# A change to a kernel

A Trainium2 kernel in raw Bass for eight cores. Each change is traced through the code before it is run; then its result is given, and at the end why.

## The inputs

The reference program's inputs, by name, type and shape, before any split over the cores:

~~~text
dense_ctx: float32 [512, 16]
ids: int32 [512, 39]
tbl_0: float32 [125000, 16]
tbl_1: float32 [1000, 16]
tbl_2: float32 [125000, 16]
tbl_3: float32 [125000, 16]
tbl_4: float32 [125000, 16]
tbl_5: float32 [125000, 16]
tbl_6: float32 [1250, 16]
tbl_7: float32 [1250, 16]
tbl_8: float32 [12500, 16]
tbl_9: float32 [1250, 16]
tbl_10: float32 [1000, 16]
tbl_11: float32 [12500, 16]
tbl_12: float32 [125000, 16]
tbl_13: float32 [125000, 16]
tbl_14: float32 [1000, 16]
tbl_15: float32 [1250, 16]
tbl_16: float32 [12500, 16]
tbl_17: float32 [1000, 16]
tbl_18: float32 [125000, 16]
tbl_19: float32 [12500, 16]
tbl_20: float32 [125000, 16]
tbl_21: float32 [125000, 16]
tbl_22: float32 [125000, 16]
tbl_23: float32 [125000, 16]
tbl_24: float32 [1000, 16]
tbl_25: float32 [125000, 16]
tbl_26: float32 [1000, 16]
tbl_27: float32 [12500, 16]
tbl_28: float32 [125000, 16]
tbl_29: float32 [12500, 16]
tbl_30: float32 [1250, 16]
tbl_31: float32 [1250, 16]
tbl_32: float32 [1000, 16]
tbl_33: float32 [1250, 16]
tbl_34: float32 [1250, 16]
tbl_35: float32 [12500, 16]
tbl_36: float32 [1250, 16]
tbl_37: float32 [12500, 16]
tbl_38: float32 [1250, 16]
W_top1: float32 [400, 512]
b_top1: float32 [512]
W_top2: float32 [512, 256]
b_top2: float32 [256]
W_top3: float32 [256, 1]
L0_rec_W0: float32 [128, 1521]
L0_rec_b0: float32 [128]
L0_rec_W1: float32 [128, 4992]
L0_rec_b1: float32 [128]
L0_rec_W2: float32 [128, 4992]
L0_rec_b2: float32 [128]
~~~

## The kernel

This version passes the check below. Parts that the changes do not touch are left out, as marked.

~~~python
from contextlib import ExitStack
import numpy as np
import concourse.bass as bass
from concourse import mybir
ALU = mybir.AluOpType
ACT = mybir.ActivationFunctionType
AX_X = mybir.AxisListType.X
F32 = mybir.dt.float32
F32R = mybir.dt.float32r
I32 = mybir.dt.int32
CORES = 8
P = 128
BANK = 512
BATCH, F, D = 512, 39, 16
H = 128
B = BATCH // CORES
TILE_B = P // D
TILES = B // TILE_B
SINGLES = 2
GATHERS = 3
GATHER_F = F // GATHERS
ROWS = TILE_B * GATHER_F
GROUP = P // F
GROUP_ROWS = GROUP * F
GROUPS = (TILES - SINGLES) // GROUP
GROUP_AT = SINGLES * GATHERS
NGATHER = GROUP_AT + GROUPS * TILE_B
UNITS = SINGLES + GROUPS
def unit_of(t):
    return t if t < SINGLES else SINGLES + (t - SINGLES) // GROUP
def tiles_of(u):
    first = u if u < SINGLES else SINGLES + (u - SINGLES) * GROUP
    return first, first + (1 if u < SINGLES else GROUP)
def gathers_of(u):
    first = u * GATHERS if u < SINGLES else GROUP_AT + (u - SINGLES) * TILE_B
    return first, first + (GATHERS if u < SINGLES else TILE_B)
NDELTA = (F + 1) // 2
PAIRS = NDELTA * F
CHUNK_DELTAS = P // F
PAIR_ROWS = CHUNK_DELTAS * F
PAIR_CHUNKS = -(-NDELTA // CHUNK_DELTAS)
PAD_PAIRS = PAIR_CHUNKS * PAIR_ROWS
QUAD_PARTS = [[(0, 2), (2, 4), (4, PAIR_CHUNKS)], [(0, 4), (4, PAIR_CHUNKS)]]
WRAPPED = F + NDELTA - 1
WRAPPED_ROWS = F + PAIR_CHUNKS * CHUNK_DELTAS - 1
JC = BANK // H
CHUNKS = -(-F // JC)
FIELDS = [list(range(c * JC, min(F, c * JC + JC))) for c in range(CHUNKS)]
VBANKS = 5
LAST_G2_BANK = (TILES * CHUNKS - VBANKS) % VBANKS
ACT_CHUNKS = [[1, 3, 5, 7, 9]] * (TILES - 1) + [[0, 2, 4, 6, 8]]
DVE_CHUNKS = [[c for c in range(CHUNKS) if c not in a] for a in ACT_CHUNKS]
NPROD = max(len(a) for a in ACT_CHUNKS)
G2_FIRST = 12
G2_FIELDS = [(0, G2_FIRST), (G2_FIRST, F + 1)]
FE = F + 1
K_TOP = 3
N1, N2 = 512, 256
M1, M2 = N1 // P, N2 // P
WIDE = 96
COL_B0, COL_B2, COL_BT1 = 0, 1, 2
COL_BT2 = COL_BT1 + M1
COL_WT3 = COL_BT2 + M2
NCOLS = COL_WT3 + M2
CONST_IDENT, CONST_TILE = 0, P
CONST_BSEL = CONST_TILE + TILE_B
CONST_JSEL = CONST_BSEL + TILE_B
CONST_FOLD = CONST_JSEL + GATHER_F
NCONST = CONST_FOLD + WIDE
X0_AT = PAIR_CHUNKS * P
SIDE_X1, SIDE_G2 = 0, P
TURN_AT = 0
FORM_AT = 4
Z1_AT = 5
PRODUCTS_AT = [0, 8] + [6] * (TILES - 2)
FINISH_AT = [0, 5, 5] + [4] * (TILES - 3)
G2_AT = 9
LAYER0_FROM = [2, 4] + [2] * (TILES - 2)
LAYER0_PARTS = [range(0, 3), range(3, 5), range(5, 7)]
SPREAD_IN = {2: 2, 4: 3}
W2_FROM = 1
W1_AHEAD = [2] * 4 + [4] * (CHUNKS - 4)
B1_AT = 4
WARM = [16, 4, 1, 0]
GATHER_STEPS = [0, 5, 5, TILE_B]
def w2_chunks(t):
    c = 2 * (t - W2_FROM)
    return (c, c + 1) if 0 <= c < CHUNKS else ()
def parts_done(t, n):
    return sum(len(QUAD_PARTS[u]) for u in range(t)) + n
def x0_done(u):
    return 2 * min(u, SINGLES) + max(u - SINGLES, 0) + 1
def dve_chunk(t, c):
    return c in DVE_CHUNKS[t]
def sums_done(t, c):
    before = sum(len(FIELDS[x]) for u in range(t) for x in DVE_CHUNKS[u])
    return before + sum(len(FIELDS[x]) for x in DVE_CHUNKS[t] if x <= c)
def muls_done(t, k):
    before = sum(len(FIELDS[x]) for u in range(t) for x in ACT_CHUNKS[u])
    return before + sum(len(FIELDS[x]) for x in ACT_CHUNKS[t][:k + 1])
def pool_chunks(t):
    return len(ACT_CHUNKS[t]) - (t == TILES - 1)
def partials_done(t, i):
    return sum(len(ACT_CHUNKS[u]) for u in range(t)) + i
def build_program():
    return bass.Bass("TRN2", target_bir_lowering=False)
def bass_dlrm(nc, table, index, consts, cols, w0, b1, w1, w2, dense, wt1_h, wt1_d, wt2_h, y):
    ctx = ExitStack()
    with ctx:
        def sb(name, shape, dt=F32):
            return ctx.enter_context(nc.sbuf_tensor(name, shape, dt))
        def sem(name):
            return ctx.enter_context(nc.semaphore(name))
        index_raw = sb("index_raw", [GROUP_ROWS, 2, NGATHER], I32)
        row_of = sb("row_of", [GROUP_ROWS, NGATHER], I32)
        const_sb = sb("const_sb", [P, NCONST])
        col_sb = sb("col_sb", [P, NCOLS])
        ident = const_sb[:, CONST_IDENT:CONST_IDENT + P]
        tile_mask = const_sb[:, CONST_TILE:CONST_TILE + TILE_B]
        sample_mask = const_sb[0:ROWS, CONST_BSEL:CONST_BSEL + TILE_B]
        parts_fold = const_sb[:, CONST_FOLD:CONST_FOLD + WIDE]
        field_select = const_sb[0:ROWS, CONST_JSEL:CONST_JSEL + GATHER_F]
        b1_row = sb("b1_row", [P, H])
        emb = sb("emb", [GROUP_ROWS, NGATHER, D])
# ... lines 125 to 130 left out
        x0_rows = nc.dram_tensor("x0_rows", (TILES - SINGLES, WRAPPED_ROWS, P), F32, kind="Internal").ap()
# ... lines 132 to 134 left out
        w_raw = sb("w_raw", [P, F * H])
        w1_hi = sb("w1_hi", [P, F * H], F32R)
        w1_lo = sb("w1_lo", [P, F * H], F32R)
        w2_parts = sb("w2_parts", [P, 2, F * H], F32R)
        x1_hi = sb("x1_hi", [P, TILES, P], F32R)
        x1_lo = sb("x1_lo", [P, TILES, P], F32R)
        acc = sb("acc", [P, 2, 2 * H])
        prod = sb("prod", [P, NPROD, JC * H])
        partial = sb("partial", [P, 2, JC * H])
        x2 = sb("x2", [P, 2, H])
        g2_parts = sb("g2_parts", [P, FE, 2, B], F32R)
        z2 = sb("z2", [P, WIDE])
        b0_x16 = sb("b0_x16", [P, 1])
        b2_x16 = sb("b2_x16", [P, 1])
        z1_raw = sb("z1_raw", [P, B])
        z1 = sb("z1", [P, WIDE])
        z3_parts = sb("z3_parts", [2 * B, 2 * H])
        z3 = sb("z3", [P, WIDE])
        dense_sb = sb("dense_sb", [D, WIDE])
        wt1 = sb("wt1", [P, K_TOP, N1])
# ... lines 155 to 159 left out
        v = ctx.enter_context(nc.psum_tensor("v", [P, VBANKS, BANK], F32))
        quad_ps = ctx.enter_context(nc.psum_tensor("quad_ps", [P, 2 * BANK], F32))
        side = ctx.enter_context(nc.psum_tensor("side", [P, BANK], F32))
        x0_ps = [v[:, VBANKS - 1, 0:F] if u == 1 else quad_ps[:, X0_AT:X0_AT + GROUP_ROWS] for u in range(UNITS)]
        def quad_part_ps(t, a, b):
            if t == 0 and a < QUAD_PARTS[0][0][1]:
                return v[0:PAIR_ROWS, 1, a * P:b * P]
            return quad_ps[0:PAIR_ROWS, a * P:b * P]
        idle_ps = v[:, 0, 0:P]
        x1_ps = [side[:, SIDE_X1:SIDE_X1 + P] if t < SINGLES else quad_ps[:, 0:P] for t in range(TILES)]
        g2_ps = [side[:, SIDE_G2:SIDE_G2 + TILE_B * FE]] * (TILES - 1) + [v[:, LAST_G2_BANK, 0:TILE_B * FE]]
        h1_ps = [quad_ps[:, (c // 2) * BANK + (c % 2) * WIDE:][:, 0:WIDE] for c in range(M1)]
        z3_parts_ps, z3_ps = v[:, (LAST_G2_BANK + 1) % VBANKS, 0:2 * H], side[:, 0:WIDE]
        h2_ps = [v[:, (LAST_G2_BANK + 2 + c) % VBANKS, 0:WIDE] for c in range(M2)]
        y_ps = v[0:1, (LAST_G2_BANK + 2 + M2) % VBANKS, 0:WIDE]
        s_index, s_const, s_cols, s_b1, s_w0 = (sem(n) for n in ("s_index", "s_const", "s_cols", "s_b1", "s_w0"))
        s_w1 = [sem(f"s_w1_{c}") for c in range(CHUNKS)]
        s_w2 = [sem(f"s_w2_{c}") for c in range(0, CHUNKS, 2)]
        s_top, s_out = sem("s_top"), sem("s_out")
        s_field = [[sem(f"s_field{u}_{n}") for n in range(GATHERS)] for u in range(SINGLES)]
        s_gathered = [sem(f"s_gathered{u}") for u in range(SINGLES, UNITS)]
# ... lines 181 to 184 left out
        s_zeros = sem("s_zeros")
        s_w0_sum = sem("s_w0_sum")
        s_w1_hi, s_w1_lo = sem("s_w1_hi"), sem("s_w1_lo")
        s_w2_hi = sem("s_w2_hi")
        s_w2_lo_pool, s_w2_lo_dve = sem("s_w2_lo_pool"), sem("s_w2_lo_dve")
        s_scaled = sem("s_scaled")
        s_emb_spread = sem("s_emb_spread")
        s_x0_ps = sem("s_x0_ps")
# ... lines 193 to 206 left out
        s_joined = sem("s_joined")
        s_x2 = sem("s_x2")
        s_g2_ps = sem("s_g2_ps")
        s_g2_hi, s_g2_lo = sem("s_g2_hi"), sem("s_g2_lo")
        s_g2_last_hi = sem("s_g2_last_hi")
        s_z2 = sem("s_z2")
        s_z1_full = sem("s_z1_full")
        s_z3_parts_ps, s_z3_parts = sem("s_z3_parts_ps"), sem("s_z3_parts")
        s_z3_ps, s_z3 = sem("s_z3_ps"), sem("s_z3")
        s_h1_ps, s_h2_ps, s_y_ps = sem("s_h1_ps"), sem("s_h2_ps"), sem("s_y_ps")
        s_h1_act, s_h1_dve, s_h2_act, s_h2_dve = (sem(n) for n in ("s_h1_act", "s_h1_dve", "s_h2_act", "s_h2_dve"))
        s_y = sem("s_y")
        def chunk_cols(c):
            return slice(FIELDS[c][0] * H, (FIELDS[c][-1] + 1) * H)
        block = ctx.enter_context(nc.Block())
        @block.sync
        def _(sp):
            sp.dma_start(index_raw[:, :, :], index).then_inc(s_index, 16)
            sp.dma_start(const_sb[:, :], consts).then_inc(s_const, 16)
            sp.dma_start(w0_raw[:, :, :], w0).then_inc(s_w0, 16)
            sp.dma_start(col_sb[:, :], cols).then_inc(s_cols, 16)
            for c in range(CHUNKS):
                if c >= W1_AHEAD[c]:
                    sp.wait_ge(s_w1[c - W1_AHEAD[c]], 16)
                if c == B1_AT:
                    sp.dma_start(b1_row[:, :], b1.broadcast_to([P, H])).then_inc(s_b1, 16)
                sp.dma_start(w_raw[:, chunk_cols(c)], w1[:, chunk_cols(c)]).then_inc(s_w1[c], 16)
            def lay_w2(c):
                a, b = FIELDS[c][0] * H, (FIELDS[c + 1][-1] + 1) * H
                sp.wait_ge(s_w1_lo, c + 2)
                sp.dma_start(w_raw[:, a:b], w2[:, a:b]).then_inc(s_w2[c // 2], 16)
            def lay_rows(t):
                u = unit_of(t)
                row = (t - tiles_of(u)[0]) * F
                g, h = gathers_of(u)
                sp.wait_ge(s_gathered[u - SINGLES], 16 * TILE_B)
                for at, n in ((0, F), (F, WRAPPED_ROWS - F)):
                    sp.dma_start(x0_rows[t - SINGLES, at:at + n, :].rearrange("j (g d) -> j g d", d=D),
                                 emb[row:row + n, g:h, :]).then_inc(s_x0_rows[t - SINGLES], 16)
            def lay_pairs(t):
                rows = x0_rows[t - SINGLES, :, :]
                sp.wait_ge(s_x0_rows[t - SINGLES], 32)
                if t - 2 >= SINGLES:
                    sp.wait_ge(s_quad_rows, t - 1 - SINGLES)
                else:
                    sp.wait_ge(s_w0_sum, 1)
                first = bass.AP(tensor=rows.tensor, offset=rows.offset, ap=[[0, CHUNK_DELTAS], [P, F], [1, P]])
                sp.dma_start(pair_first[:, t % 2, :], first).then_inc(s_pairs[t - SINGLES], 16)
                for e in range(CHUNK_DELTAS):
                    second = bass.AP(tensor=rows.tensor, offset=rows.offset + e * P,
                                     ap=[[P, F], [CHUNK_DELTAS * P, PAIR_CHUNKS], [1, P]])
                    sp.dma_start(pair_second[e * F:(e + 1) * F, t % 2, :].rearrange("j (c p) -> j c p", p=P),
                                 second).then_inc(s_pairs[t - SINGLES], 16)
            for t in range(SINGLES, TILES):
                first, end = tiles_of(unit_of(t))
                if t == first:
                    lay_rows(t)
                lay_pairs(t)
                if t == first:
                    for other in range(first + 1, end):
                        lay_rows(other)
                if 2 * (t - SINGLES) < CHUNKS:
                    lay_w2(2 * (t - SINGLES))
            sp.wait_ge(s_zeros, 1)
            sp.dma_start(dense_sb[:, 0:B], dense).then_inc(s_top, 16)
            sp.dma_start(wt1_dense[:, :], wt1_d).then_inc(s_top, 16)
            sp.dma_start(wt1[:, :, :], wt1_h).then_inc(s_top, 16)
            sp.dma_start(wt2[:, :, :], wt2_h).then_inc(s_top, 16)
            sp.wait_ge(s_y, 1)
            sp.dma_start(y, y_row[:, :]).then_inc(s_out, 16)
            sp.wait_ge(s_out, 16)
        @block.gpsimd
        def _(pool):
            def gather(u, first=0, end=None):
                a, b = gathers_of(u)
                rows = ROWS if u < SINGLES else GROUP_ROWS
                for g in range(a + first, b if end is None else a + end):
                    nc.gpsimd.indirect_dma_start(
                        emb[0:rows, g, :], None, table,
                        bass.IndirectOffsetOnAxis(row_of[0:rows, g:g + 1], 0)).then_inc(
                            s_field[u][g - a] if u < SINGLES else s_gathered[u - SINGLES], 16)
            def spread_x0(t):
                pool.wait_ge(s_x0, x0_done(t))
                pool.wait_ge(s_ready, 1)
                nc.gpsimd.tensor_tensor(
                    spread[:, t, :, 0:F], tile_mask.unsqueeze(2).broadcast_to([P, TILE_B, F]),
                    x0[:, t, 0:F].unsqueeze(1).broadcast_to([P, TILE_B, F]), ALU.mult).then_inc(s_spread, 1)
            def sum_products(t):
                into, last = partial[:, t % 2, :], pool_chunks(t) - 1
                for k in range(1, last + 1):
                    w = len(FIELDS[ACT_CHUNKS[t][k]]) * H
                    if k > 1:
                        pool.wait_ge(s_partial, partials_done(t, k - 1))
                    elif t >= 2:
                        pool.wait_ge(s_x2, t - 1)
                    pool.wait_ge(s_mul, muls_done(t, k))
                    out = prod[:, last, :] if t == TILES - 1 and k == last else into
                    nc.gpsimd.tensor_tensor(out[:, 0:w], prod[:, 0, 0:w] if k == 1 else into[:, 0:w],
                                            prod[:, k, 0:w], ALU.add).then_inc(s_partial, 1)
                if t < TILES - 1:
                    pool.wait_ge(s_partial, partials_done(t, last))
                    nc.gpsimd.tensor_tensor(into[:, 0:2 * H], into[:, 0:2 * H], into[:, 2 * H:4 * H],
                                            ALU.add).then_inc(s_partial, 1)
            def w2_low(c):
                pool.wait_ge(s_w2_hi, c + 1)
                nc.gpsimd.tensor_tensor(w2_parts[:, 1, chunk_cols(c)], w_raw[:, chunk_cols(c)],
                                        w2_parts[:, 0, chunk_cols(c)].bitcast(F32), ALU.subtract).then_inc(s_w2_lo_pool, 1)
            for one in (z1, z2, z3, dense_sb):
                nc.gpsimd.memset(one[:, B:WIDE], 0.0)
            for several in (h1, h2):
                ins = nc.gpsimd.memset(several[:, :, B:WIDE], 0.0)
            ins.then_inc(s_zeros, 1)
            pool.wait_ge(s_index, 16)
            nc.gpsimd.tensor_tensor(row_of[:, :], index_raw[:, 0, :], index_raw[:, 1, :], ALU.add).then_inc(s_row_of, 1)
            pool.wait_ge(s_row_of, 1)
            for u in range(UNITS - 1):
                gather(u)
            pool.wait_ge(s_const, 16)
            for t in range(TILES):
                if t < SINGLES:
                    spread_x0(t)
                if t < len(GATHER_STEPS) - 1:
                    gather(UNITS - 1, GATHER_STEPS[t], GATHER_STEPS[t + 1])
                if t > 0 and w2_chunks(t - 1):
                    w2_low(w2_chunks(t - 1)[0])
                sum_products(t)
        @block.scalar
        def _(act):
            def w1_high(c):
                act.wait_ge(s_w1[c], 16)
                nc.scalar.activation(w1_hi[:, chunk_cols(c)], w_raw[:, chunk_cols(c)], ACT.Copy).then_inc(s_w1_hi, 1)
            def copy_x0(u):
                a, b = tiles_of(u)
                formed = x0_ps[u][:, 0:(b - a) * F].rearrange("p (t j) -> p t j", j=F)
                act.wait_ge(s_x0_ps, u + 1)
                nc.scalar.activation(x0[:, a:b, 0:F], formed, ACT.Copy).then_inc(s_x0, 1)
                if u < SINGLES:
                    nc.scalar.activation(x0[:, a:b, F:WRAPPED], formed[:, :, 0:WRAPPED - F], ACT.Copy).then_inc(s_x0, 1)
            def spread_part(u, n):
                a, b = tiles_of(u)
                if n == 0:
                    act.wait_ge(s_ready, 1)
                    act.wait_ge(s_x0, x0_done(u))
                nc.scalar.activation(spread[:, a:b, n, 0:F], x0[:, a:b, 0:F], ACT.Copy,
                                     scale=tile_mask[:, n:n + 1]).then_inc(s_spread_group, 1)
            def copy_quad(t):
                for part, (a, b) in enumerate(QUAD_PARTS[t]):
                    act.wait_ge(s_quad_ps, parts_done(t, part + 1))
                    nc.scalar.activation(quad[:, t % 2, a * P:b * P], quad_part_ps(t, a, b), ACT.Copy).then_inc(s_quad, 1)
            def x1_high(t):
                if t == 0:
                    act.wait_ge(s_cols, 16)
                act.wait_ge(s_x1_ps, t + 1)
                nc.scalar.activation(x1_hi[:, t, :], x1_ps[t], ACT.Identity,
                                     bias=col_sb[:, COL_B0:COL_B0 + 1]).then_inc(s_x1_hi, 1)
            def products(t, c):
                k = ACT_CHUNKS[t].index(c)
                act.wait_ge(s_v, t * CHUNKS + c + 1)
                if t > 0:
                    act.wait_ge(s_partial, partials_done(t - 1, max(k, 1)))
                for x, j in enumerate(FIELDS[c]):
                    nc.scalar.activation(prod[:, k, x * H:(x + 1) * H],
                                         v[:, (t * CHUNKS + c) % VBANKS, x * H:(x + 1) * H],
                                         ACT.Copy, scale=x0[:, t, j:j + 1]).then_inc(s_mul, 1)
            def g2_high(t):
                act.wait_ge(s_g2_ps, t + 1)
                nc.scalar.activation(g2_parts[:, :, 0, t * TILE_B:(t + 1) * TILE_B],
                                     g2_ps[t].rearrange("p (b j) -> p j b", b=TILE_B), ACT.Copy).then_inc(s_g2_hi, 1)
            def w2_high(c):
                act.wait_ge(s_w2[c // 2], 16)
                nc.scalar.activation(w2_parts[:, 0, chunk_cols(c)], w_raw[:, chunk_cols(c)], ACT.Copy).then_inc(s_w2_hi, 1)
            for c in range(2):
                w1_high(c)
            copy_x0(0)
# ... lines 381 to 388 left out
            nc.scalar.mul(b0_x16[:, :], col_sb[:, COL_B0:COL_B0 + 1], float(D)).then_inc(s_scaled, 1)
            nc.scalar.mul(b2_x16[:, :], col_sb[:, COL_B2:COL_B2 + 1], float(D)).then_inc(s_scaled, 1)
            for t in range(TILES):
                for c in range(CHUNKS):
# ... lines 393 to 399 left out
                        x1_high(t + 1)
                    if not dve_chunk(t, c):
                        products(t, c)
                    if c == 8:
                        for e in w2_chunks(t):
                            w2_high(e)
                    if (t, c) == (TILES - 1, Z1_AT):
                        act.wait_ge(s_z1, TILES)
                        act.wait_ge(s_scaled, 2)
                        nc.scalar.activation(z1[:, 0:B], z1_raw[:, :], ACT.Identity,
                                             bias=b0_x16[:, 0:1]).then_inc(s_z1_full, 1)
                if t > 0:
                    g2_high(t - 1)
            act.wait_ge(s_z3_parts_ps, 1)
            nc.scalar.activation(z3_parts[:, :], z3_parts_ps, ACT.Copy).then_inc(s_z3_parts, 1)
            act.wait_ge(s_z3_ps, 1)
            nc.scalar.activation(z3[:, 0:B], z3_ps[:, 0:B], ACT.Identity, bias=b2_x16[:, 0:1]).then_inc(s_z3, 1)
            act.wait_ge(s_h1_ps, 1)
            for c in range(M1 // 2):
                nc.scalar.activation(h1[:, c, 0:B], h1_ps[c][:, 0:B], ACT.Relu,
                                     bias=col_sb[:, COL_BT1 + c:COL_BT1 + c + 1]).then_inc(s_h1_act, 1)
            act.wait_ge(s_h2_ps, 1)
            nc.scalar.activation(h2[:, 0, 0:B], h2_ps[0][:, 0:B], ACT.Relu, bias=col_sb[:, COL_BT2:COL_BT2 + 1]).then_inc(s_h2_act, 1)
            act.wait_ge(s_y_ps, 1)
            nc.scalar.activation(y_row[:, :], y_ps[:, 0:B], ACT.Copy).then_inc(s_y, 1)
        @block.vector
        def _(dve):
            def w1_low(c):
                dve.wait_ge(s_w1_hi, c + 1)
                nc.vector.tensor_tensor(w1_lo[:, chunk_cols(c)], w_raw[:, chunk_cols(c)], w1_hi[:, chunk_cols(c)].bitcast(F32),
                                        ALU.subtract).then_inc(s_w1_lo, 1)
            def spread_emb(t):
                if t == 0:
                    dve.wait_ge(s_const, 16)
                for n in range(GATHERS):
                    dve.wait_ge(s_field[t][n], 16)
                    nc.vector.tensor_tensor(
                        emb_spread[:, t, n, :, :],
                        emb[0:ROWS, t * GATHERS + n, :].unsqueeze(1).broadcast_to([ROWS, TILE_B, D]),
                        sample_mask.unsqueeze(2).broadcast_to([ROWS, TILE_B, D]), ALU.mult).then_inc(s_emb_spread, 1)
# ... lines 440 to 448 left out
            def row_products(t):
                dve.wait_ge(s_pairs[t - SINGLES], 16 * (1 + CHUNK_DELTAS))
                dve.wait_ge(s_x1_ps, t - 1)
                nc.vector.tensor_tensor(
                    quad[:, t % 2, :].rearrange("q (c p) -> q c p", p=P),
                    pair_second[:, t % 2, :].rearrange("q (c p) -> q c p", p=P),
                    pair_first[:, t % 2, :].unsqueeze(1).broadcast_to([PAIR_ROWS, PAIR_CHUNKS, P]),
                    ALU.mult).then_inc(s_quad_rows, 1)
            def x1_low(t):
                dve.wait_ge(s_x1_hi, t + 1)
                nc.vector.scalar_tensor_tensor(out=x1_lo[:, t, :], in0=x1_ps[t], scalar=col_sb[:, COL_B0:COL_B0 + 1],
                                               in1=x1_hi[:, t, :].bitcast(F32), op0=ALU.add,
                                               op1=ALU.subtract).then_inc(s_x1_lo, 1)
                nc.vector.tensor_reduce(z1_raw[:, t * TILE_B:(t + 1) * TILE_B],
                                        x1_ps[t].rearrange("p (b d) -> p b d", d=D), AX_X, ALU.add).then_inc(s_z1, 1)
            def g2_low(t):
                dve.wait_ge(s_g2_hi, t + 1)
                high = g2_parts[:, :, 0, t * TILE_B:(t + 1) * TILE_B]
                nc.vector.tensor_tensor(g2_parts[:, :, 1, t * TILE_B:(t + 1) * TILE_B],
                                        g2_ps[t].rearrange("p (b j) -> p j b", b=TILE_B), high.bitcast(F32),
                                        ALU.subtract).then_inc(s_g2_lo, 1)
            def w2_low(c):
                dve.wait_ge(s_w2_hi, c + 1)
                nc.vector.tensor_tensor(w2_parts[:, 1, chunk_cols(c)], w_raw[:, chunk_cols(c)],
                                        w2_parts[:, 0, chunk_cols(c)].bitcast(F32), ALU.subtract).then_inc(s_w2_lo_dve, 1)
            def sums(t, c):
                done = sums_done(t, c) - len(FIELDS[c])
                k = done - sums_done(t, -1)
                dve.wait_ge(s_v, t * CHUNKS + c + 1)
                if t == 0 and k == 0:
                    dve.wait_ge(s_b1, 16)
                if k == 0 and t >= 2:
                    dve.wait_ge(s_x2, t - 1)
                for x, j in enumerate(FIELDS[c]):
                    into = acc[:, t % 2, (k % 2) * H:(k % 2) * H + H]
                    term = v[:, (t * CHUNKS + c) % VBANKS, x * H:(x + 1) * H]
                    weight = x0[:, t, j:j + 1]
                    if k >= 2:
                        dve.wait_ge(s_sum, done - 1)
                    if k == 1:
                        nc.vector.tensor_scalar(into, term, weight, None, ALU.mult).then_inc(s_sum, 1)
                    else:
                        nc.vector.scalar_tensor_tensor(out=into, in0=term, scalar=weight,
                                                       in1=b1_row[:, :] if k == 0 else into,
                                                       op0=ALU.mult, op1=ALU.add).then_inc(s_sum, 1)
                    k += 1
                    done += 1
            def finish_x2(t):
                dve.wait_ge(s_sum, sums_done(t, CHUNKS))
                dve.wait_ge(s_partial, partials_done(t + 1, 0))
                nc.vector.tensor_tensor(acc[:, t % 2, :], acc[:, t % 2, :], partial[:, t % 2, 0:2 * H],
                                        ALU.add).then_inc(s_joined, 1)
                dve.wait_ge(s_joined, t + 1)
                if t >= 2:
                    dve.wait_ge(s_g2_ps, t - 1)
                nc.vector.tensor_tensor(x2[:, t % 2, :], acc[:, t % 2, 0:H], acc[:, t % 2, H:2 * H],
                                        ALU.add).then_inc(s_x2, 1)
# ... lines 506 to 508 left out
            nc.vector.tensor_copy(spread[:, :, :, F], tile_mask.unsqueeze(1).broadcast_to([P, TILES, TILE_B])).then_inc(s_ready, 1)
            dve.wait_ge(s_w0, 16)
            nc.vector.tensor_tensor(w0_sum[:, :], w0_raw[:, 0, :], w0_raw[:, 1, :], ALU.add).then_inc(s_w0_sum, 1)
            w1_low(0)
            spread_emb(0)
# ... lines 514 to 522 left out
            for t in range(TILES):
                for c in range(CHUNKS):
                    if dve_chunk(t, c):
                        sums(t, c)
                    if (t, c) == (1, 0):
                        row_products(2)
                    if c == 1 and t > 1:
                        g2_low(t - 2)
                        if w2_chunks(t - 1):
                            w2_low(w2_chunks(t - 1)[1])
                    if c == FINISH_AT[t] and t > 0:
                        finish_x2(t - 1)
                    if c == LAYER0_FROM[t] + len(LAYER0_PARTS) and t + 1 < TILES:
# ... lines 536 to 539 left out
            last = pool_chunks(t) - 1
            dve.wait_ge(s_partial, partials_done(t, last))
            dve.wait_ge(s_mul, muls_done(t, last + 1))
            dve.wait_ge(s_g2_ps, t - 1)
            nc.vector.tensor_reduce(x2[:, t % 2, :], prod[:, last:last + 2, :].rearrange("p k (x h) -> p h (k x)", x=JC),
                                    AX_X, ALU.add).then_inc(s_x2, 1)
            g2_low(TILES - 2)
            dve.wait_ge(s_g2_ps, TILES)
            for n, (a, b) in enumerate(G2_FIELDS):
                whole = g2_ps[t].rearrange("p (b j) -> p j b", b=TILE_B)[:, a:b, :]
                high, low = (g2_parts[:, a:b, e, t * TILE_B:(t + 1) * TILE_B] for e in range(2))
                nc.vector.tensor_copy(high, whole).then_inc(s_g2_last_hi, 1)
                dve.wait_ge(s_g2_last_hi, n + 1)
                nc.vector.tensor_tensor(low, whole, high.bitcast(F32), ALU.subtract).then_inc(s_g2_lo, 1)
            dve.wait_ge(s_g2_hi, TILES - 1)
            dve.wait_ge(s_g2_lo, TILES + 1)
            nc.vector.tensor_tensor(z2[:, 0:B], g2_parts[:, F, 0, :].bitcast(F32), g2_parts[:, F, 1, :].bitcast(F32),
                                    ALU.add).then_inc(s_z2, 1)
            dve.wait_ge(s_h1_ps, 2)
            for c in range(M1 // 2, M1):
                nc.vector.tensor_scalar(h1[:, c, 0:B], h1_ps[c][:, 0:B], col_sb[:, COL_BT1 + c:COL_BT1 + c + 1], 0.0,
                                        ALU.add, ALU.max).then_inc(s_h1_dve, 1)
            dve.wait_ge(s_h2_ps, 2)
            nc.vector.tensor_scalar(h2[:, 1, 0:B], h2_ps[1][:, 0:B], col_sb[:, COL_BT2 + 1:COL_BT2 + 2], 0.0,
                                    ALU.add, ALU.max).then_inc(s_h2_dve, 1)
        @block.tensor
        def _(pe):
            def form_x0(u):
                a, b = tiles_of(u)
                if u >= SINGLES:
                    pe.wait_ge(s_quad, parts_done(SINGLES, 0))
                    pe.wait_ge(s_x0, x0_done(u) - 1)
                if u < SINGLES:
                    for n in range(GATHERS):
                        pe.wait_ge(s_emb_spread, u * GATHERS + n + 1)
                        ins = nc.tensor.matmul(x0_ps[u][:, n * GATHER_F:(n + 1) * GATHER_F],
                                               emb_spread[:, u, n, :, :].rearrange("r b d -> r (b d)"), field_select,
                                               start=True, stop=True)
                else:
                    g, h = gathers_of(u)
                    pe.wait_ge(s_gathered[u - SINGLES], 16 * TILE_B)
                    ins = nc.tensor.transpose(x0_ps[u], emb[:, g:h, :].rearrange("r g d -> r (g d)"),
                                              ident[0:GROUP_ROWS, 0:GROUP_ROWS])
                ins.then_inc(s_x0_ps, 1)
# ... lines 584 to 593 left out
            def layer0(t, chunks):
                if t == 0:
                    pe.wait_ge(s_w0_sum, 1)
                elif chunks[0] == 0:
                    if t == SINGLES:
                        pe.wait_ge(s_quad, parts_done(SINGLES, 0))
                    else:
                        pe.wait_ge(s_z1, t)
                for c in chunks:
                    if t < SINGLES:
                        pe.wait_ge(s_quad, parts_done(t, [c < b for a, b in QUAD_PARTS[t]].index(True) + 1))
                    else:
                        pe.wait_ge(s_quad_rows, t - SINGLES + 1)
                    ins = nc.tensor.matmul(x1_ps[t], w0_sum[:, c * H:(c + 1) * H], quad[:, t % 2, c * P:(c + 1) * P],
                                           start=(c == 0), stop=(c == PAIR_CHUNKS - 1))
                if chunks[-1] == PAIR_CHUNKS - 1:
                    ins.then_inc(s_x1_ps, 1)
            def layer1(t, c):
# ... lines 612 to 627 left out
                if c == 0:
                    pe.wait_ge(s_x1_lo, t + 1)
                nc.tensor.matmul(out, x1_lo[:, t, :], w1_hi[:, chunk_cols(c)], start=False, stop=True).then_inc(s_v, 1)
            def form_g2(t, terms=()):
                if t < SINGLES:
                    pe.wait_ge(s_spread, t + 1)
                else:
                    pe.wait_ge(s_spread_group, TILE_B * (unit_of(t) - SINGLES + 1))
                if t == 0:
                    pe.wait_ge(s_z1, SINGLES)
                elif t < TILES - 1:
                    pe.wait_ge(s_g2_lo, t)
                over = spread[:, t, :, :].rearrange("p b j -> p (b j)")
                for n, (term, added) in enumerate(terms):
                    pe.wait_ge(s_sum, added)
                    nc.tensor.matmul(g2_ps[t], term, over, start=(n == 0), stop=False)
                pe.wait_ge(s_x2, t + 1)
                nc.tensor.matmul(g2_ps[t], x2[:, t % 2, :], over, start=not terms, stop=True).then_inc(s_g2_ps, 1)
            def keep_warm(n):
                for _ in range(n):
                    nc.tensor.matmul(idle_ps, ident, ident, start=True, stop=True)
            pe.wait_ge(s_const, 16)
# ... lines 650 to 657 left out
            for t in range(TILES):
                for c in range(CHUNKS):
# ... lines 660 to 663 left out
                        layer0(t + 1, LAYER0_PARTS[c - LAYER0_FROM[t]])
                    if c == FORM_AT and t + 2 < TILES and tiles_of(unit_of(t + 2))[0] == t + 2:
                        form_x0(unit_of(t + 2))
                    if c == G2_AT and t > 0:
                        form_g2(t - 1)
            def add_z2(chunks):
                for c in chunks:
                    nc.tensor.matmul(h1_ps[c], wt1[:, 1, c * P:(c + 1) * P], z2[:, :], start=False, stop=False,
                                     skip_group_check=True)
            pe.wait_ge(s_zeros, 1)
            pe.wait_ge(s_z1_full, 1)
            pe.wait_ge(s_top, 64)
            for c in range(M1):
                nc.tensor.matmul(h1_ps[c], wt1[:, 0, c * P:(c + 1) * P], z1[:, :], start=(c % 2 == 0), stop=False,
                                 skip_group_check=True)
            t, added = TILES - 1, sums_done(TILES - 1, CHUNKS)
            halves = [(added - sums_done(t, -1)) % 2, (added - sums_done(t, -1) + 1) % 2]
            form_g2(t, terms=[(acc[:, t % 2, h * H:(h + 1) * H], added - 1 + n) for n, h in enumerate(halves)])
            for c in range(M1):
                nc.tensor.matmul(h1_ps[c], wt1_dense[:, c * P:(c + 1) * P], dense_sb[:, :], start=False, stop=False,
                                 skip_group_check=True)
            pe.wait_ge(s_mul, muls_done(TILES - 1, CHUNKS))
            pe.wait_ge(s_w2_lo_pool, CHUNKS // 2)
            pe.wait_ge(s_w2_lo_dve, CHUNKS // 2)
            for j in range(F):
                if j in (0, G2_FIRST):
                    pe.wait_ge(s_g2_lo, TILES + (j > 0))
                ins = nc.tensor.matmul(z3_parts_ps, g2_parts[:, j, :, :].rearrange("k e b -> k (e b)"),
                                       w2_parts[:, :, j * H:(j + 1) * H], start=(j == 0), stop=(j == F - 1))
            ins.then_inc(s_z3_parts_ps, 1)
            pe.wait_ge(s_z2, 1)
            add_z2(range(M1 // 2))
            pe.wait_ge(s_z3_parts, 1)
            for part in range(2):
                ins = nc.tensor.matmul(z3_ps, z3_parts[:, part * H:(part + 1) * H], parts_fold, start=(part == 0),
                                       stop=(part == 1))
            ins.then_inc(s_z3_ps, 1)
            add_z2(range(M1 // 2, M1))
            pe.wait_ge(s_z3, 1)
            for c in range(M1):
                ins = nc.tensor.matmul(h1_ps[c], wt1[:, 2, c * P:(c + 1) * P], z3[:, :], start=False, stop=True,
                                       skip_group_check=True)
                if c % 2 == 1:
                    ins.then_inc(s_h1_ps, 1)
            for c in range(M2):
                for k in range(M1):
# ... lines 710 to 713 left out
                    ins = nc.tensor.matmul(h2_ps[c], wt2[:, k, c * P:(c + 1) * P], h1[:, k, :], start=(k == 0),
                                           stop=(k == M1 - 1))
                ins.then_inc(s_h2_ps, 1)
            for k in range(M2):
                pe.wait_ge(s_h2_dve if k else s_h2_act, 1)
                ins = nc.tensor.matmul(y_ps, col_sb[:, COL_WT3 + k:COL_WT3 + k + 1], h2[:, k, :], start=(k == 0),
                                       stop=(k == M2 - 1))
            ins.then_inc(s_y_ps, 1)
def constants():
    out = np.zeros((P, NCONST), np.float32)
    out[:, CONST_IDENT:CONST_IDENT + P] = np.eye(P, dtype=np.float32)
    for p in range(P):
        out[p, CONST_TILE + p // D] = 1.0
        out[p, CONST_FOLD + p % B] = 1.0
    for r in range(ROWS):
        out[r, CONST_BSEL + r // GATHER_F] = 1.0
        out[r, CONST_JSEL + r % GATHER_F] = 1.0
    return out
def gather_layout(fields):
    out = np.zeros((GROUP_ROWS, NGATHER), fields.dtype)
    singles = fields[:SINGLES * TILE_B].reshape(SINGLES, TILE_B, GATHERS, GATHER_F)
    out[:ROWS, :GROUP_AT] = singles.transpose(1, 3, 0, 2).reshape(ROWS, GROUP_AT)
    groups = fields[SINGLES * TILE_B:].reshape(GROUPS, GROUP, TILE_B, F)
    out[:, GROUP_AT:] = groups.transpose(1, 3, 0, 2).reshape(GROUP_ROWS, GROUPS * TILE_B)
    return out
def pair_layout(w):
    rows = np.zeros((PAD_PAIRS, H), np.float32)
    for q in range(PAIRS):
        delta, j = divmod(q, F)
        rows[q] = w[:, j, (j + delta) % F]
    return rows.reshape(PAIR_CHUNKS, PAIR_ROWS, H).transpose(1, 0, 2).reshape(PAIR_ROWS, PAIR_CHUNKS * H)
def columns(a):
    return np.asarray(a).reshape(-1, P).T
def kernel(**inputs):
# ... lines 748 to 750 left out
    def given(name, each):
        each = [np.ascontiguousarray(a) for a in each]
        for c in range(CORES):
            maps[c][f"in_{name}_dram"] = each[c % len(each)]
        return nc.dram_tensor(f"in_{name}_dram", each[0].shape, mybir.dt.from_np(each[0].dtype), kind="ExternalInput").ap()
# ... lines 756 to 767 left out
    w2 = np.asarray(inputs["L0_rec_W2"]).reshape(H, F, H).transpose(2, 1, 0).reshape(H, F * H)
# ... lines 769 to 772 left out
    y = nc.dram_tensor("out_y_dram", (1, B), F32, kind="ExternalOutput").ap()
# ... lines 774 to 782 left out
~~~

## The check

Each version is built for the chip and then run in the instruction-level simulator with its race detector on. The run must end, and the outputs must be finite and agree with the reference within bounds. A version can fail by a data race, a semaphore race, a deadlock, NaN or inf, wrong values, a read of memory that it has not written, or a refusal by the build. The simulator fills memory that was never written with NaN and refuses most reads of bytes that still belong to an earlier tile.

## Change 1, to the kernel above

~~~diff
--- before.py
+++ after.py
@@ -58,6 +58,10 @@
 N1, N2 = 512, 256
 M1, M2 = N1 // P, N2 // P
 WIDE = 96
+QUARTER = 32
+QUARTERS = P // QUARTER
+HALF_B = QUARTER
+HALF_T = HALF_B // TILE_B
 COL_B0, COL_B2, COL_BT1 = 0, 1, 2
 COL_BT2 = COL_BT1 + M1
 COL_WT3 = COL_BT2 + M2
@@ -66,7 +70,7 @@
 CONST_BSEL = CONST_TILE + TILE_B
 CONST_JSEL = CONST_BSEL + TILE_B
 CONST_FOLD = CONST_JSEL + GATHER_F
-NCONST = CONST_FOLD + WIDE
+NCONST = CONST_FOLD + HALF_B
 X0_AT = PAIR_CHUNKS * P
 SIDE_X1, SIDE_G2 = 0, P
 TURN_AT = 0
@@ -78,14 +82,12 @@
 LAYER0_FROM = [2, 4] + [2] * (TILES - 2)
 LAYER0_PARTS = [range(0, 3), range(3, 5), range(5, 7)]
 SPREAD_IN = {2: 2, 4: 3}
-W2_FROM = 1
+Z3_TILE = 6
+Z3_STEPS = [0, 4, 8, 12, 16, 20, 24, 28, 32, 36, F]
 W1_AHEAD = [2] * 4 + [4] * (CHUNKS - 4)
 B1_AT = 4
 WARM = [16, 4, 1, 0]
 GATHER_STEPS = [0, 5, 5, TILE_B]
-def w2_chunks(t):
-    c = 2 * (t - W2_FROM)
-    return (c, c + 1) if 0 <= c < CHUNKS else ()
 def parts_done(t, n):
     return sum(len(QUAD_PARTS[u]) for u in range(t)) + n
 def x0_done(u):
@@ -118,7 +120,7 @@
         ident = const_sb[:, CONST_IDENT:CONST_IDENT + P]
         tile_mask = const_sb[:, CONST_TILE:CONST_TILE + TILE_B]
         sample_mask = const_sb[0:ROWS, CONST_BSEL:CONST_BSEL + TILE_B]
-        parts_fold = const_sb[:, CONST_FOLD:CONST_FOLD + WIDE]
+        parts_fold = const_sb[:, CONST_FOLD:CONST_FOLD + HALF_B]
         field_select = const_sb[0:ROWS, CONST_JSEL:CONST_JSEL + GATHER_F]
         b1_row = sb("b1_row", [P, H])
         emb = sb("emb", [GROUP_ROWS, NGATHER, D])
@@ -135,20 +137,21 @@
         w_raw = sb("w_raw", [P, F * H])
         w1_hi = sb("w1_hi", [P, F * H], F32R)
         w1_lo = sb("w1_lo", [P, F * H], F32R)
-        w2_parts = sb("w2_parts", [P, 2, F * H], F32R)
+        w2_sb = sb("w2_sb", [P, F * H])
         x1_hi = sb("x1_hi", [P, TILES, P], F32R)
         x1_lo = sb("x1_lo", [P, TILES, P], F32R)
         acc = sb("acc", [P, 2, 2 * H])
         prod = sb("prod", [P, NPROD, JC * H])
         partial = sb("partial", [P, 2, JC * H])
         x2 = sb("x2", [P, 2, H])
-        g2_parts = sb("g2_parts", [P, FE, 2, B], F32R)
-        z2 = sb("z2", [P, WIDE])
+        g2_flat = sb("g2_flat", [P, F * B + WIDE])
+        g2_sb = g2_flat[:, 0:FE * B].rearrange("p (j b) -> p j b", b=B)
+        z2 = g2_flat[:, F * B:F * B + WIDE]
         b0_x16 = sb("b0_x16", [P, 1])
         b2_x16 = sb("b2_x16", [P, 1])
         z1_raw = sb("z1_raw", [P, B])
         z1 = sb("z1", [P, WIDE])
-        z3_parts = sb("z3_parts", [2 * B, 2 * H])
+        z3_parts = sb("z3_parts", [P, 2, H])
         z3 = sb("z3", [P, WIDE])
         dense_sb = sb("dense_sb", [D, WIDE])
         wt1 = sb("wt1", [P, K_TOP, N1])
@@ -169,12 +172,13 @@
         x1_ps = [side[:, SIDE_X1:SIDE_X1 + P] if t < SINGLES else quad_ps[:, 0:P] for t in range(TILES)]
         g2_ps = [side[:, SIDE_G2:SIDE_G2 + TILE_B * FE]] * (TILES - 1) + [v[:, LAST_G2_BANK, 0:TILE_B * FE]]
         h1_ps = [quad_ps[:, (c // 2) * BANK + (c % 2) * WIDE:][:, 0:WIDE] for c in range(M1)]
-        z3_parts_ps, z3_ps = v[:, (LAST_G2_BANK + 1) % VBANKS, 0:2 * H], side[:, 0:WIDE]
+        z3_parts_ps = [quad_ps[:, BANK:BANK + H], v[:, (LAST_G2_BANK + 1) % VBANKS, 0:H]]
+        z3_ps = [quad_ps[:, BANK + H:BANK + H + HALF_B], side[:, 0:HALF_B]]
         h2_ps = [v[:, (LAST_G2_BANK + 2 + c) % VBANKS, 0:WIDE] for c in range(M2)]
         y_ps = v[0:1, (LAST_G2_BANK + 2 + M2) % VBANKS, 0:WIDE]
         s_index, s_const, s_cols, s_b1, s_w0 = (sem(n) for n in ("s_index", "s_const", "s_cols", "s_b1", "s_w0"))
         s_w1 = [sem(f"s_w1_{c}") for c in range(CHUNKS)]
-        s_w2 = [sem(f"s_w2_{c}") for c in range(0, CHUNKS, 2)]
+        s_w2 = sem("s_w2")
         s_top, s_out = sem("s_top"), sem("s_out")
         s_field = [[sem(f"s_field{u}_{n}") for n in range(GATHERS)] for u in range(SINGLES)]
         s_gathered = [sem(f"s_gathered{u}") for u in range(SINGLES, UNITS)]
@@ -185,8 +189,6 @@
         s_zeros = sem("s_zeros")
         s_w0_sum = sem("s_w0_sum")
         s_w1_hi, s_w1_lo = sem("s_w1_hi"), sem("s_w1_lo")
-        s_w2_hi = sem("s_w2_hi")
-        s_w2_lo_pool, s_w2_lo_dve = sem("s_w2_lo_pool"), sem("s_w2_lo_dve")
         s_scaled = sem("s_scaled")
         s_emb_spread = sem("s_emb_spread")
         s_x0_ps = sem("s_x0_ps")
@@ -207,9 +209,8 @@
         s_joined = sem("s_joined")
         s_x2 = sem("s_x2")
         s_g2_ps = sem("s_g2_ps")
-        s_g2_hi, s_g2_lo = sem("s_g2_hi"), sem("s_g2_lo")
-        s_g2_last_hi = sem("s_g2_last_hi")
-        s_z2 = sem("s_z2")
+        s_g2 = sem("s_g2")
+        s_g2_last = sem("s_g2_last")
         s_z1_full = sem("s_z1_full")
         s_z3_parts_ps, s_z3_parts = sem("s_z3_parts_ps"), sem("s_z3_parts")
         s_z3_ps, s_z3 = sem("s_z3_ps"), sem("s_z3")
@@ -233,8 +234,7 @@
                 sp.dma_start(w_raw[:, chunk_cols(c)], w1[:, chunk_cols(c)]).then_inc(s_w1[c], 16)
             def lay_w2(c):
                 a, b = FIELDS[c][0] * H, (FIELDS[c + 1][-1] + 1) * H
-                sp.wait_ge(s_w1_lo, c + 2)
-                sp.dma_start(w_raw[:, a:b], w2[:, a:b]).then_inc(s_w2[c // 2], 16)
+                sp.dma_start(w2_sb[:, a:b], w2[:, a:b]).then_inc(s_w2, 16)
             def lay_rows(t):
                 u = unit_of(t)
                 row = (t - tiles_of(u)[0]) * F
@@ -307,10 +307,6 @@
                     pool.wait_ge(s_partial, partials_done(t, last))
                     nc.gpsimd.tensor_tensor(into[:, 0:2 * H], into[:, 0:2 * H], into[:, 2 * H:4 * H],
                                             ALU.add).then_inc(s_partial, 1)
-            def w2_low(c):
-                pool.wait_ge(s_w2_hi, c + 1)
-                nc.gpsimd.tensor_tensor(w2_parts[:, 1, chunk_cols(c)], w_raw[:, chunk_cols(c)],
-                                        w2_parts[:, 0, chunk_cols(c)].bitcast(F32), ALU.subtract).then_inc(s_w2_lo_pool, 1)
             for one in (z1, z2, z3, dense_sb):
                 nc.gpsimd.memset(one[:, B:WIDE], 0.0)
             for several in (h1, h2):
@@ -327,8 +323,6 @@
                     spread_x0(t)
                 if t < len(GATHER_STEPS) - 1:
                     gather(UNITS - 1, GATHER_STEPS[t], GATHER_STEPS[t + 1])
-                if t > 0 and w2_chunks(t - 1):
-                    w2_low(w2_chunks(t - 1)[0])
                 sum_products(t)
         @block.scalar
         def _(act):
@@ -368,13 +362,17 @@
                     nc.scalar.activation(prod[:, k, x * H:(x + 1) * H],
                                          v[:, (t * CHUNKS + c) % VBANKS, x * H:(x + 1) * H],
                                          ACT.Copy, scale=x0[:, t, j:j + 1]).then_inc(s_mul, 1)
-            def g2_high(t):
+            def g2_out(t):
                 act.wait_ge(s_g2_ps, t + 1)
-                nc.scalar.activation(g2_parts[:, :, 0, t * TILE_B:(t + 1) * TILE_B],
-                                     g2_ps[t].rearrange("p (b j) -> p j b", b=TILE_B), ACT.Copy).then_inc(s_g2_hi, 1)
-            def w2_high(c):
-                act.wait_ge(s_w2[c // 2], 16)
-                nc.scalar.activation(w2_parts[:, 0, chunk_cols(c)], w_raw[:, chunk_cols(c)], ACT.Copy).then_inc(s_w2_hi, 1)
+                nc.scalar.activation(g2_sb[:, :, t * TILE_B:(t + 1) * TILE_B],
+                                     g2_ps[t].rearrange("p (b j) -> p j b", b=TILE_B), ACT.Copy).then_inc(s_g2, 1)
+            def z3_out(half):
+                act.wait_ge(s_z3_parts_ps, half + 1)
+                nc.scalar.activation(z3_parts[:, half, :], z3_parts_ps[half], ACT.Copy).then_inc(s_z3_parts, 1)
+            def z3_full(half):
+                act.wait_ge(s_z3_ps, half + 1)
+                nc.scalar.activation(z3[:, half * HALF_B:(half + 1) * HALF_B], z3_ps[half], ACT.Identity,
+                                     bias=b2_x16[:, 0:1]).then_inc(s_z3, 1)
             for c in range(2):
                 w1_high(c)
             copy_x0(0)
@@ -400,20 +398,19 @@
                         x1_high(t + 1)
                     if not dve_chunk(t, c):
                         products(t, c)
-                    if c == 8:
-                        for e in w2_chunks(t):
-                            w2_high(e)
+                    if (t, c) == (Z3_TILE + 1, 1):
+                        z3_out(0)
+                    if (t, c) == (Z3_TILE + 1, 7):
+                        z3_full(0)
                     if (t, c) == (TILES - 1, Z1_AT):
                         act.wait_ge(s_z1, TILES)
                         act.wait_ge(s_scaled, 2)
                         nc.scalar.activation(z1[:, 0:B], z1_raw[:, :], ACT.Identity,
                                              bias=b0_x16[:, 0:1]).then_inc(s_z1_full, 1)
                 if t > 0:
-                    g2_high(t - 1)
-            act.wait_ge(s_z3_parts_ps, 1)
-            nc.scalar.activation(z3_parts[:, :], z3_parts_ps, ACT.Copy).then_inc(s_z3_parts, 1)
-            act.wait_ge(s_z3_ps, 1)
-            nc.scalar.activation(z3[:, 0:B], z3_ps[:, 0:B], ACT.Identity, bias=b2_x16[:, 0:1]).then_inc(s_z3, 1)
+                    g2_out(t - 1)
+            z3_out(1)
+            z3_full(1)
             act.wait_ge(s_h1_ps, 1)
             for c in range(M1 // 2):
                 nc.scalar.activation(h1[:, c, 0:B], h1_ps[c][:, 0:B], ACT.Relu,
@@ -461,16 +458,6 @@
                                                op1=ALU.subtract).then_inc(s_x1_lo, 1)
                 nc.vector.tensor_reduce(z1_raw[:, t * TILE_B:(t + 1) * TILE_B],
                                         x1_ps[t].rearrange("p (b d) -> p b d", d=D), AX_X, ALU.add).then_inc(s_z1, 1)
-            def g2_low(t):
-                dve.wait_ge(s_g2_hi, t + 1)
-                high = g2_parts[:, :, 0, t * TILE_B:(t + 1) * TILE_B]
-                nc.vector.tensor_tensor(g2_parts[:, :, 1, t * TILE_B:(t + 1) * TILE_B],
-                                        g2_ps[t].rearrange("p (b j) -> p j b", b=TILE_B), high.bitcast(F32),
-                                        ALU.subtract).then_inc(s_g2_lo, 1)
-            def w2_low(c):
-                dve.wait_ge(s_w2_hi, c + 1)
-                nc.vector.tensor_tensor(w2_parts[:, 1, chunk_cols(c)], w_raw[:, chunk_cols(c)],
-                                        w2_parts[:, 0, chunk_cols(c)].bitcast(F32), ALU.subtract).then_inc(s_w2_lo_dve, 1)
             def sums(t, c):
                 done = sums_done(t, c) - len(FIELDS[c])
                 k = done - sums_done(t, -1)
@@ -526,10 +513,6 @@
                         sums(t, c)
                     if (t, c) == (1, 0):
                         row_products(2)
-                    if c == 1 and t > 1:
-                        g2_low(t - 2)
-                        if w2_chunks(t - 1):
-                            w2_low(w2_chunks(t - 1)[1])
                     if c == FINISH_AT[t] and t > 0:
                         finish_x2(t - 1)
                     if c == LAYER0_FROM[t] + len(LAYER0_PARTS) and t + 1 < TILES:
@@ -543,18 +526,10 @@
             dve.wait_ge(s_g2_ps, t - 1)
             nc.vector.tensor_reduce(x2[:, t % 2, :], prod[:, last:last + 2, :].rearrange("p k (x h) -> p h (k x)", x=JC),
                                     AX_X, ALU.add).then_inc(s_x2, 1)
-            g2_low(TILES - 2)
             dve.wait_ge(s_g2_ps, TILES)
             for n, (a, b) in enumerate(G2_FIELDS):
-                whole = g2_ps[t].rearrange("p (b j) -> p j b", b=TILE_B)[:, a:b, :]
-                high, low = (g2_parts[:, a:b, e, t * TILE_B:(t + 1) * TILE_B] for e in range(2))
-                nc.vector.tensor_copy(high, whole).then_inc(s_g2_last_hi, 1)
-                dve.wait_ge(s_g2_last_hi, n + 1)
-                nc.vector.tensor_tensor(low, whole, high.bitcast(F32), ALU.subtract).then_inc(s_g2_lo, 1)
-            dve.wait_ge(s_g2_hi, TILES - 1)
-            dve.wait_ge(s_g2_lo, TILES + 1)
-            nc.vector.tensor_tensor(z2[:, 0:B], g2_parts[:, F, 0, :].bitcast(F32), g2_parts[:, F, 1, :].bitcast(F32),
-                                    ALU.add).then_inc(s_z2, 1)
+                nc.vector.tensor_copy(g2_sb[:, a:b, t * TILE_B:(t + 1) * TILE_B],
+                                      g2_ps[t].rearrange("p (b j) -> p j b", b=TILE_B)[:, a:b, :]).then_inc(s_g2_last, 1)
             dve.wait_ge(s_h1_ps, 2)
             for c in range(M1 // 2, M1):
                 nc.vector.tensor_scalar(h1[:, c, 0:B], h1_ps[c][:, 0:B], col_sb[:, COL_BT1 + c:COL_BT1 + c + 1], 0.0,
@@ -636,13 +611,24 @@
                 if t == 0:
                     pe.wait_ge(s_z1, SINGLES)
                 elif t < TILES - 1:
-                    pe.wait_ge(s_g2_lo, t)
+                    pe.wait_ge(s_g2, t)
                 over = spread[:, t, :, :].rearrange("p b j -> p (b j)")
                 for n, (term, added) in enumerate(terms):
                     pe.wait_ge(s_sum, added)
                     nc.tensor.matmul(g2_ps[t], term, over, start=(n == 0), stop=False)
                 pe.wait_ge(s_x2, t + 1)
                 nc.tensor.matmul(g2_ps[t], x2[:, t % 2, :], over, start=not terms, stop=True).then_inc(s_g2_ps, 1)
+            def z3_terms(half, fields):
+                for j in fields:
+                    q = j % QUARTERS
+                    ins = nc.tensor.matmul(z3_parts_ps[half][q * QUARTER:(q + 1) * QUARTER, :],
+                                           g2_sb[:, j, half * HALF_B:(half + 1) * HALF_B], w2_sb[:, j * H:(j + 1) * H],
+                                           start=(j < QUARTERS), stop=(j >= F - QUARTERS))
+                if fields[-1] == F - 1:
+                    ins.then_inc(s_z3_parts_ps, 1)
+            def fold_z3(half):
+                pe.wait_ge(s_z3_parts, half + 1)
+                nc.tensor.matmul(z3_ps[half], z3_parts[:, half, :], parts_fold, start=True, stop=True).then_inc(s_z3_ps, 1)
             def keep_warm(n):
                 for _ in range(n):
                     nc.tensor.matmul(idle_ps, ident, ident, start=True, stop=True)
@@ -664,6 +650,13 @@
                         layer0(t + 1, LAYER0_PARTS[c - LAYER0_FROM[t]])
                     if c == FORM_AT and t + 2 < TILES and tiles_of(unit_of(t + 2))[0] == t + 2:
                         form_x0(unit_of(t + 2))
+                    if t == Z3_TILE:
+                        if c == 0:
+                            pe.wait_ge(s_w2, 16 * (CHUNKS // 2))
+                            pe.wait_ge(s_g2, HALF_T)
+                        z3_terms(0, range(Z3_STEPS[c], Z3_STEPS[c + 1]))
+                    if (t, c) == (Z3_TILE + 1, 5):
+                        fold_z3(0)
                     if c == G2_AT and t > 0:
                         form_g2(t - 1)
             def add_z2(chunks):
@@ -673,6 +666,7 @@
             pe.wait_ge(s_zeros, 1)
             pe.wait_ge(s_z1_full, 1)
             pe.wait_ge(s_top, 64)
+            pe.wait_ge(s_z3, 1)
             for c in range(M1):
                 nc.tensor.matmul(h1_ps[c], wt1[:, 0, c * P:(c + 1) * P], z1[:, :], start=(c % 2 == 0), stop=False,
                                  skip_group_check=True)
@@ -683,23 +677,14 @@
                 nc.tensor.matmul(h1_ps[c], wt1_dense[:, c * P:(c + 1) * P], dense_sb[:, :], start=False, stop=False,
                                  skip_group_check=True)
             pe.wait_ge(s_mul, muls_done(TILES - 1, CHUNKS))
-            pe.wait_ge(s_w2_lo_pool, CHUNKS // 2)
-            pe.wait_ge(s_w2_lo_dve, CHUNKS // 2)
-            for j in range(F):
-                if j in (0, G2_FIRST):
-                    pe.wait_ge(s_g2_lo, TILES + (j > 0))
-                ins = nc.tensor.matmul(z3_parts_ps, g2_parts[:, j, :, :].rearrange("k e b -> k (e b)"),
-                                       w2_parts[:, :, j * H:(j + 1) * H], start=(j == 0), stop=(j == F - 1))
-            ins.then_inc(s_z3_parts_ps, 1)
-            pe.wait_ge(s_z2, 1)
+            pe.wait_ge(s_g2, TILES - 1)
+            for n, (a, b) in enumerate(G2_FIELDS):
+                pe.wait_ge(s_g2_last, n + 1)
+                z3_terms(1, range(a, min(b, F)))
             add_z2(range(M1 // 2))
-            pe.wait_ge(s_z3_parts, 1)
-            for part in range(2):
-                ins = nc.tensor.matmul(z3_ps, z3_parts[:, part * H:(part + 1) * H], parts_fold, start=(part == 0),
-                                       stop=(part == 1))
-            ins.then_inc(s_z3_ps, 1)
+            fold_z3(1)
             add_z2(range(M1 // 2, M1))
-            pe.wait_ge(s_z3, 1)
+            pe.wait_ge(s_z3, 2)
             for c in range(M1):
                 ins = nc.tensor.matmul(h1_ps[c], wt1[:, 2, c * P:(c + 1) * P], z3[:, :], start=False, stop=True,
                                        skip_group_check=True)
@@ -724,7 +709,7 @@
     out[:, CONST_IDENT:CONST_IDENT + P] = np.eye(P, dtype=np.float32)
     for p in range(P):
         out[p, CONST_TILE + p // D] = 1.0
-        out[p, CONST_FOLD + p % B] = 1.0
+        out[p, CONST_FOLD + p % HALF_B] = 1.0
     for r in range(ROWS):
         out[r, CONST_BSEL + r // GATHER_F] = 1.0
         out[r, CONST_JSEL + r % GATHER_F] = 1.0
~~~

### Trace

1. Hunks in order.
- Constants: `QUARTER` 32, `QUARTERS` 4, `HALF_B` 32, `HALF_T` 4. `NCONST` shrinks. `Z3_TILE` is 6 and `Z3_STEPS` has 11 entries. `w2_chunks` goes.
- SBUF: `w2_sb` replaces `w2_parts`. `g2_flat`, with views `g2_sb` and `z2`, replaces `g2_parts` and the old `z2`. `z3_parts` becomes [128, 2, 128].
- PSUM: `z3_parts_ps` is quad_ps 512:640 and a `v` bank. `z3_ps` is quad_ps 640:672 and side 0:32.
- Semaphores: one `s_w2`, plus `s_g2` and `s_g2_last`. The hi, lo and `s_z2` ones go.
- sync: `lay_w2` writes `w2_sb` without a wait.
- gpsimd: `w2_low` goes.
- scalar: `g2_out`, `z3_out`, `z3_full`; half 0 is handled inside tile 7.
- vector: `g2_low`, `w2_low` and the z2 sum go; the last g2 is plain copies.
- tensor: `z3_terms`, `fold_z3`, a new `s_z3` wait, a rewritten tail.
- `constants()`: fold by `p % HALF_B`.

2. Sizes. B=64, TILE_B=8, TILES=8, CHUNKS=10, F=39, FE=40. `w2_sb` takes 19968 bytes where `w2_parts` took 39936, and `g2_flat` 10368 where `g2_parts` took 20480. `z3_parts` stays at 1024. SBUF shrinks. `g2_sb` covers columns 0:2560 and `z2` covers 2496:2592. Field 39 therefore sits at 2496:2560, the first 64 columns of `z2`, and `z2[:, B:WIDE]` is 2560:2592, zeroed on Pool and outside `g2_sb`.

3. Is all of `w2_sb` written before PE reads it? On sync `2 * (t - SINGLES) < CHUNKS` holds for t=2..6, giving c=0,2,4,6,8. The column ranges are fields 0–7, 8–15, 16–23, 24–31, 32–38. Five DMAs add 80 to `s_w2`, and PE waits for `16 * (CHUNKS // 2)` = 80, the full total. The Trainium skill's DMA page warns that partial counts on a shared semaphore prove nothing; 80 cannot be reached without every increment. The dropped `s_w1_lo` wait protected `w_raw`, which w2 no longer touches.

4. Can that wait lock up? The fifth DMA follows `lay_pairs(6)`, which needs `s_quad_rows` >= 3, so row_products(2..4). Those need `s_x1_ps` only up to 3, long before PE's tile 6. `lay_pairs(7)` comes after the DMA. The `s_g2` >= 4 wait needs `g2_out(3)`, at the end of ACT's tile 4, fed by form_g2(3) at PE (4, 9). No cycle.

5. First half, PE tile 6. c=0 handles j=0..3, c=5 handles 20..23, c=9 handles 36..38. Each j writes partitions 32q with q=j%4. K=128, M=32, N=128, all F32. Starts are j=0,1,2,3, one per quadrant; stops are j=35,36,37,38, on q=3,0,1,2, one each. Does a start in one quadrant clear another's partial sum? The Trainium skill's PSUM page says a zero region is one bank by the quadrants written, and groups in different quadrants are independent. Output starts 0/32/64/96 are the legal column tiles, and different column tiles may write one bank together. The increment falls on j=38, and since matmuls complete in program order that covers all four quadrants.

6. Bank 1 of quad_ps at tile 6: who else is there? X0_AT=896, so unit 3's x0 (896:1013) is in this bank and `copy_x0(3)` reads it on ACT. form_x0(3) is issued at t=3, since tile 5 opens that unit. Could its read still run at PE (6, 0)? `SPREAD_IN` gives unit 3 to tile 4, and `spread_part` with n=0 waits `s_x0` at `x0_done(3)`, so the copy is complete there. The call site is left out. Independently, tile-5 products and sums read `x0[:, 5]`, and reuse of `v` banks in tile 5 needs those. `g2_out(3)` comes after tile 4's work on the in-order ACT queue. `x1_ps` for t>=2 is 0:128, in bank 0, so layer0(7) and its readers do not share the bank. No conflict remains.

7. Does PE's read of `g2_sb[:, j, 0:32]` overlap ACT's later writes? Tiles 0..3 fill columns 0:32, ordered by `s_g2` >= 4. g2_out(4) writes 32:40 of each field, g2_out(5) 40:48, interleaved with the reads but disjoint in bytes. Nothing has to order them.

8. Fold of half 0. ACT (7, 1): `z3_out(0)` waits `s_z3_parts_ps` 1, met at PE (6, 9). PE (7, 5): `fold_z3(0)` waits `s_z3_parts` 1, then writes 640:672 with start=True. That clears bits in the bank, not data, and the partial sums have already been read. ACT (7, 7): `z3_full(0)` waits `s_z3_ps` 1. PE needs nothing from ACT beyond chunk 7 to reach its (7, 5), so the three waits chain forward. `b2_x16` is ready because (7, 5) on ACT already waited `s_scaled` 2.

9. Fold arithmetic: `parts_fold[p, p % 32]`=1, lhsT [128, 128], rhs [128, 32], so out[h, b] sums the four quadrants. `z3` receives 0:32 and later 32:64; Pool zeroes 64:96. The shapes agree.

10. h1 reuse. `h1_ps[2]` is 512:608 and `h1_ps[3]` 608:704, on top of both half-0 areas. PE waits `s_z3` 1 before the first h1 matmul, and z3_full(0) comes after z3_out(0) on ACT. Bank 0's readers are covered by `s_z1_full`, which follows `s_z1` = 8.

11. Second half. LAST_G2_BANK=(80-5)%5=0, so `z3_parts_ps[1]` is `v` bank 1, used by chunks 1 and 6 of tile 7. Chunk 6 belongs to ACT and is covered by `s_mul`; chunk 1 belongs to DVE and is covered by form_g2's `s_sum` terms, the last of which waits for all sums. DVE copies g2 from bank 0 meanwhile, a different bank. `s_g2` >= 7 covers tiles 4..6, and `s_g2_last` 1 and 2 cover fields 0–11 and 12–39. Ranges are 0..11 and 12..38; the increment comes at 38.

12. `fold_z3(1)` writes side 0:32. Its bank's last reader is g2_out(6), inside `s_g2` >= 7. ACT then reads side while add_z2 writes quad_ps. The z2 matmuls need field 39, included in `s_g2_last` 2, plus `s_zeros`. The final wait `s_z3` 2 covers both halves.

13. Removed waits. form_g2 now waits `s_g2` >= t for the side bank, whose only reader is ACT, so DVE needs no place in it. For t=7 the output is in `v`. DVE's dropped `s_g2_hi` waits guarded only `g2_low`; finish_x2 and sums keep `s_g2_ps`, `s_x2` and `s_sum`. Pool's dropped wait guarded only `w2_low`. The printed code has no remaining reader of the deleted names.

14. Weighing. No fault was found. The riskiest new access is the tile-6 write into quad_ps bank 1, closed by `pe.wait_ge(s_g2, HALF_T)` with the `s_x0` wait in `spread_part`. Some doubt remains over how the group check treats four open groups in one bank, and over the omitted ACT call sites. Plain F32 products should not lose accuracy against split F32R. The forecast is a pass.

Verdict before the run: it passes the check (chance of passing: 79 in 100).

### Result

The version passed the check. It also gave the right result on a Trainium2 chip.

## Why change 1 passed

A near version failed with a data race:

~~~text
PsumBankConflict: PSUM bank conflict (core 0): PE WRITE(quad_ps) and the earlier Activation READ(quad_ps) both use PSUM bank 6, partitions 0-31, and nothing orders them: the earlier instruction is Activation instruction #205 and engine PE is only synchronized with Activation instructions through #200.
Prior Instruction I-624 : ACT Activation out=[dt.float32@z3_set:[[96, 128], [1, 32]]] in=[dt.float32@quad_ps_set+640:[[1024, 128], [1, 32]], dt.float32@b2_x16_set:[[1, 128], [1, 1]], 1, 0] func=ActivationFunctionType.Identity  update:S[s_z3]++1
[cut]
~~~

From that version to this one:

~~~diff
--- before.py
+++ after.py
@@ -667,4 +667,5 @@
             pe.wait_ge(s_z1_full, 1)
             pe.wait_ge(s_top, 64)
+            pe.wait_ge(s_z3, 1)
             for c in range(M1):
                 nc.tensor.matmul(h1_ps[c], wt1[:, 0, c * P:(c + 1) * P], z1[:, :], start=(c % 2 == 0), stop=False,
~~~

`h1_ps[2]` and `h1_ps[3]` are quad_ps columns 512:608 and 608:704, the bank that the change also gives to `z3_parts_ps[0]` (512:640) and `z3_ps[0]` (640:672). The riskiest meeting is therefore PE's first h1 matmuls against ACT's `z3_full(0)`, which reads 640:672. The kept line is `pe.wait_ge(s_z3, 1)`, placed before those matmuls. `z3_full(0)` is the first increment of `s_z3`, and on the in-order ACT queue it follows `z3_out(0)`.

The near version lacks exactly that line. Its message names the pair: a PE write of quad_ps and Activation #205, which reads `quad_ps_set+640` into `z3_set` and increments `s_z3`, in bank 6. PE was synchronized only through #200. That is likely the z1 activation behind `s_z1_full`: it is issued at (7, 5), four products of chunk 6 follow, and `z3_full(0)` comes at (7, 7). So `s_z1_full` cannot cover the read. The rule, two engines on one PSUM bank and quadrant must be ordered, comes from the message and the Trainium skill's PSUM page. This version also gave the right result on the chip; no chip result is shown for the near version.

The trace in hindsight. Step 10 decided it: it names the shared columns and the `s_z3` wait. Step 14 instead calls the tile-6 write riskiest.

Step 13 has two false statements. The side bank's "only reader is ACT": `x1_low` on DVE also reads it for tiles 0 and 1, covered by `pe.wait_ge(s_z1, SINGLES)`. The `s_g2_hi` waits "guarded only `g2_low`": the one for `TILES - 1` preceded the z2 sum, replaced by `s_g2_last` and `s_g2` waits on PE.

Step 7's "interleaved with the reads" does not hold in time for `g2_out(5)`: it waits on `form_g2(5)`, which PE issues at (6, 9) after the last of those reads. The bytes are disjoint either way.

Step 6 rests partly on left-out call sites and a guess about `SPREAD_IN`; step 8 on left-out layer1 waits. The result settles the open doubts over the group check and F32 accuracy.

To carry over. When a change moves an intermediate into a PSUM bank that a later matmul reuses, check that the writer is ordered after the last reader, for example by a wait, direct or through another engine's wait, on that reader's own increment or on that of a later compute instruction in its in-order queue; an earlier increment on that reader's queue, such as `s_z1_full` here, does not cover it.
